# A change to a kernel

A Trainium2 kernel in Tile for eight cores. Each change is traced through the code before it is run; then its result is given, and at the end why.

## The inputs

From the reference program:

~~~python
kernel_name = 'mk_adj_preln_d1_adj_r2_a7ce50'
_drawn_inputs = setup_float32
def setup_float32(seed: int=0):
    np.random.seed(seed)
    _w = jnp.asarray
    def _rec_inputs():
        import jax
        import jax.numpy as jnp
        _gk = jax.random.key(0)
        x = -0.0005207 + 1.001 * jax.random.normal(jax.random.fold_in(_gk, 1), (8192, 128), jnp.float32)
        _w = (1.0 + jnp.arange(8192, dtype=jnp.float32)) ** (-0.5)
        _w = _w / _w.mean()
        _pij = jnp.clip(0.000488281 * _w[:, None] * _w[None, :], 0.0, 1.0)
        _a = jax.random.uniform(jax.random.fold_in(_gk, 2), (8192, 8192)) < _pij
        _a = jnp.logical_or(_a, jnp.eye(8192, dtype=bool))
        _af = _a.astype(jnp.float32)
        _af = _af * jax.random.uniform(jax.random.fold_in(_gk, 3), (8192, 8192), jnp.float32, 0.05, 1)
        adj = _af
        return (x, adj)
    x, adj = _rec_inputs()
    def _L0_gnn_setup():
        import jax, jax.numpy as jnp
        import numpy as np
        N = 4096
        D_IN = 128
        D_OUT = 128
        key = jax.random.key(0)
        k1, k2, k3 = jax.random.split(key, 3)
        x = jax.random.normal(k1, (N, D_IN), dtype=jnp.float32)
        adj = jax.random.uniform(k2, (N, N), dtype=jnp.float32)
        W = jax.random.normal(k3, (D_OUT, D_IN), dtype=jnp.float32) * (1.0 / np.sqrt(D_IN))
        return {'x': x, 'adj': adj, 'W': W}
    _L0_gnn_all = _L0_gnn_setup()
    _L0_gnn_in = {k: v for k, v in _L0_gnn_all.items() if k in ('W',)}
    del _L0_gnn_all
    return {'x': x, 'adj': adj, 'L0_gnn_W': _L0_gnn_in['W']}
def setup_float32(seed=0):
    import zlib
    import numpy as np
    out = dict(_drawn_inputs(seed))
    spreads = {}
    factors = {}
    for name, (base, spread) in spreads.items():
        noise = np.random.default_rng([zlib.crc32(name.encode()), seed]).standard_normal(out[name].shape)
        drawn = base * np.exp(spread * noise) if base else spread * noise
        out[name] = jnp.asarray(drawn.astype(out[name].dtype))
    for name, factor in factors.items():
        out[name] = (out[name] * factor).astype(out[name].dtype)
    return out
def setup_inputs():
    return {k: jnp.asarray(v).astype(jnp.bfloat16) for k, v in setup_float32(0).items()}
~~~

## The kernel

This version passes the check below.

~~~python
import numpy as np
import concourse.bass as bass
import concourse.tile as tile
from concourse import mybir
from concourse.kernels.custom_comms.operand import get_peer_info
from concourse.libnrt import ArmIdentity
BF = mybir.dt.bfloat16
F32 = mybir.dt.float32
AF = mybir.ActivationFunctionType
ALU = mybir.AluOpType
ET = mybir.EngineType
GROUPS = [list(range(8))]
PE_SUMS = (0, 1, 2, 3)
CORE_OF = {ArmIdentity(k, n=128).logical: ArmIdentity(k, n=128).pa for k in range(128)}
def input_shard_spec():
    return {}
def kernel(tc, ins, outs):
    nc = tc.nc
    adj, x, W, out = ins["adj"], ins["x"], ins["L0_gnn_W"], outs[0]
    pid_sp = nc.sync.partition_id()
    pid_act = nc.scalar.partition_id()
    adj_v = adj.rearrange(
        "(a r kk ii par) (b c) -> r kk par a b ii c", a=4, r=8, kk=4, ii=32, par=2, b=4
    )
    x_v = x.rearrange(
        "(a r kk ii par) d -> r a ii kk (par d)", a=4, r=8, kk=4, ii=32, par=2
    )
    out_v = out.rearrange(
        "(a r kk ii par) d -> kk a ii r (par d)", a=4, r=8, kk=4, ii=32, par=2
    )
    ident_np = np.eye(128, dtype=np.float32)
    sel_np = np.tile(np.eye(32, dtype=np.float32), (4, 1))
    const_d = nc.inline_tensor(np.concatenate([ident_np, sel_np], axis=1))
    with (
        tc.sbuf_pool(name="sb", bufs=1) as sb,
        tc.sbuf_pool(name="natp", bufs=5) as natp,
        tc.psum_pool(name="ps", bufs=1) as ps,
    ):
        T = [sb.tile([128, 32, 4, 32], F32, name=f"T{n}") for n in range(8)]
        tsend = sb.tile([128, 8, 128], BF, name="tsend")
        tall = [sb.tile([128, 8, 128], BF, name=f"tall{g}") for g in range(8)]
        gath = [sb.tile([128, 8, 256], BF, name=f"gath{k}") for k in range(4)]
        R = sb.tile([128, 40], F32, name="R")
        cst = sb.tile([128, 160], F32, name="cst")
        identb = sb.tile([128, 128], BF, name="identb")
        onesb = sb.tile([128, 1], BF, name="onesb")
        zer = sb.tile([128, 256], BF, name="zer")
        xs = sb.tile([128, 8, 128], BF, name="xs")
        wsb = sb.tile([128, 128], BF, name="wsb")
        wT = sb.tile([128, 128], BF, name="wT")
        ssb = sb.tile([128, 8, 128], F32, name="ssb")
        h = sb.tile([128, 8, 128], BF, name="h")
        hT = sb.tile([128, 8, 128], BF, name="hT")
        sd = sb.tile([128, 8], F32, name="sd")
        stats = sb.tile([128, 8, 6], F32, name="stats")
        mv = sb.tile([128, 8, 2], F32, name="mv")
        rstd = sb.tile([128, 8], F32, name="rstd")
        nmr = sb.tile([128, 8], F32, name="nmr")
        eps = sb.tile([128, 1], F32, name="eps")
        dinv = sb.tile([128, 8], F32, name="dinv")
        junkA = sb.tile([128, 2048], BF, name="junkA")
        junkD = sb.tile([128, 2048], BF, name="junkD")
        orel = junkD[:].bitcast(F32).rearrange("p (n d) -> p n d", n=8)
        acc = [ps.tile([128, 2, 128], F32, name=f"acc{k}") for k in range(4)]
        def acc_of(n):
            return acc[n % 4][:, n // 4, :]
        sel = cst[:, 128:160]
        nc.gpsimd.dma_start(out=cst[:], in_=const_d[:, :])
        nc.gpsimd.dma_start(out=wsb[:], in_=W[:, :])
        def load_x(a):
            eng, pid = (nc.sync, pid_sp) if a % 2 == 0 else (nc.scalar, pid_act)
            eng.dma_start(
                out=xs[32 * a : 32 * a + 32].rearrange("p (kk pp) d -> p kk (pp d)", kk=4),
                in_=x_v[bass.ds(pid, 1), a].rearrange("o ii kk pd -> (o ii) kk pd"),
            )
        nc.vector.memset(eps[:], 1e-5)
        nc.vector.memset(onesb[:], 1.0)
        nc.vector.memset(zer[:], 0.0)
        shared = [t[:] for t in tall] + [t[:, 1:8, :] for t in gath]
        with tc.collective(replica_groups=GROUPS, shared_outs=shared, sems=12) as cc:
            with tc.manual_schedule(engines={ET.PE, ET.DVE, ET.Activation, ET.SP}):
                nats = {}
                def load(n, a):
                    t = natp.tile([128, 2048], BF, name="nat")
                    nats[n, a] = t
                    src = adj_v[bass.ds(pid_sp, 1), n // 2, n % 2, a].rearrange(
                        "o b ii c -> (o b) ii c")
                    pieces = 2 if (n, a) == (7, 3) else 1
                    w = 2048 // pieces
                    for q in range(pieces):
                        nc.sync.dma_start(out=t[:, q * w : q * w + w], in_=src[:, :, q * w : q * w + w])
                def tr(n, a):
                    nc.vector.transpose(
                        T[n][:, :, a, :],
                        nats[n, a][:].bitcast(F32).rearrange("p (k j) -> p k j", j=32),
                    )
                parts = {}
                def sum_on(eng, n, a, lo=0, hi=2048):
                    c = sum(len(v) for v in parts.values())
                    parts.setdefault((n, a), []).append(c)
                    src, col = nats[n, a][:, lo:hi], R[:, c : c + 1]
                    if eng is nc.vector:
                        nc.vector.tensor_scalar(junkD[:, lo:hi], src, 1.0, None, ALU.mult, ALU.add,
                                                accum_out=col)
                    else:
                        nc.scalar.activation(junkA[:, lo:hi], src, AF.Copy, accum_out=col)
                def digest(n, a):
                    if n in PE_SUMS:
                        tr(n, a)
                    elif a < 3:
                        tr(n, a)
                        sum_on(nc.scalar, n, a)
                    elif n < 7:
                        sum_on(nc.vector, n, a)
                        tr(n, a)
                    else:
                        sum_on(nc.scalar, n, a, 0, 1024)
                        sum_on(nc.scalar, n, a, 1024, 1408)
                        sum_on(nc.vector, n, a, 1408, 2048)
                def support():
                    nc.vector.tensor_copy(identb[:], cst[:, 0:128])
                    for n in range(8):
                        nc.vector.bn_stats(stats[:, n, :], xs[:, n, :])
                    for n in range(8):
                        nc.vector.bn_aggr(mv[:, n, :], stats[:, n, :])
                    nc.scalar.activation(rstd[:], mv[:, :, 1], AF.Sqrt, bias=eps[:])
                    nc.vector.reciprocal(rstd[:], rstd[:])
                    nc.vector.tensor_tensor(nmr[:], mv[:, :, 0], rstd[:], ALU.mult)
                    nc.vector.tensor_scalar(nmr[:], nmr[:], -1.0, None, ALU.mult)
                    for n in range(8):
                        nc.scalar.activation(
                            h[:, n, :], xs[:, n, :], AF.Relu,
                            bias=nmr[:, n : n + 1], scale=rstd[:, n : n + 1],
                        )
                    pw = ps.tile([128, 128], BF, name="pw", tag="m0")
                    nc.tensor.transpose(pw[:], wsb[:], identb[:])
                    nc.scalar.copy(wT[:], pw[:])
                    ph = ps.tile([128, 8, 128], BF, name="ph", tag="m1")
                    for n in range(8):
                        nc.tensor.transpose(ph[:, n, :], h[:, n, :], identb[:])
                    nc.scalar.copy(hT[:], ph[:])
                    for half in range(2):
                        psup = ps.tile([128, 4, 128], F32, name="psup", tag=f"m{2 * half}")
                        for q in range(4):
                            nc.tensor.matmul(psup[:, q, :], hT[:, 4 * half + q, :], wT[:],
                                             start=True, stop=True)
                        nc.scalar.copy(ssb[:, 4 * half : 4 * half + 4, :], psup[:])
                pdeg = {}
                def blocks(n):
                    return T[n][:].bitcast(BF).rearrange("p k a (ii par) -> p k par (a ii)", par=2)
                def deg_mm(n):
                    pd = ps.tile([128, 1], F32, name="pd", tag="m3")
                    pdeg[n] = pd
                    if n in PE_SUMS:
                        tb = blocks(n)
                        for k in range(32):
                            for par in range(2):
                                nc.tensor.matmul(pd[:], tb[:, k, par, :], onesb[:],
                                                 start=(k + par == 0), stop=(k + par == 32))
                        return
                    for a in range(4):
                        cols = parts[n, a]
                        for q, c in enumerate(cols):
                            nc.tensor.matmul(pd[32 * a : 32 * a + 32, :], sel, R[:, c : c + 1],
                                             start=q == 0, stop=q == len(cols) - 1)
                def deg_tail(n):
                    nc.scalar.activation(sd[:, n : n + 1], pdeg[n][:], AF.Sqrt, bias=1.0)
                    nc.vector.reciprocal(dinv[:, n : n + 1], sd[:, n : n + 1])
                    nc.vector.tensor_scalar(tsend[:, n, :], ssb[:, n, :],
                                            dinv[:, n : n + 1], None, ALU.mult)
                    inc = cc.remote_dma_broadcast_einops(
                        tall[n][:], tsend[:, n, :], remote_sem=cc.sems[n],
                        repeat="R p f -> S p R f")
                    cc.wait_inc(cc.sems[n], inc, acquire=[tall[n][:]])
                def init_acc():
                    for k in range(4):
                        nc.tensor.matmul(acc[k][:].rearrange("p a d -> p (a d)"), identb[:], zer[:],
                                         start=True, stop=False, skip_group_check=True)
                def pairs(n, g):
                    tb = blocks(n)
                    kk, par = g // 2, g % 2
                    for r in range(8):
                        nc.tensor.matmul(acc_of(n), tb[:, 4 * r + kk, par, :], tall[g][:, r, :],
                                         start=False, stop=False, skip_group_check=True)
                def own_term(n):
                    nc.tensor.matmul(acc_of(n), identb[:], tsend[:, n, :],
                                     start=False, stop=False, skip_group_check=True)
                def finish(n):
                    nc.scalar.activation(orel[:, n, :], acc_of(n), AF.Relu,
                                         scale=dinv[:, n : n + 1])
                    nc.vector.tensor_tensor(gath[n // 2][:, 0, 128 * (n % 2) : 128 * (n % 2) + 128],
                                            orel[:, n, :], xs[:, n, :], ALU.add)
                load(0, 0)
                for a in range(4):
                    load_x(a)
                for n in range(8):
                    for a in range(4):
                        if n or a:
                            load(n, a)
                support()
                init_acc()
                for n in range(8):
                    for a in range(4):
                        digest(n, a)
                        if n > 0 and n - 1 in PE_SUMS and a == 2:
                            deg_tail(n - 1)
                            own_term(n - 1)
                    if n == 7:
                        break
                    if n in PE_SUMS:
                        deg_mm(n)
                        for i in range(n):
                            pairs(i, n - 1)
                    else:
                        for i in range(n):
                            pairs(i, n - 1)
                        deg_mm(n)
                        deg_tail(n)
                        own_term(n)
                    for g in range(n):
                        pairs(n, g)
                for i in range(4):
                    pairs(i, 6)
                deg_mm(7)
                for i in range(4, 7):
                    pairs(i, 6)
                deg_tail(7)
                tr(7, 3)
                for g in range(4):
                    pairs(7, g)
                for i in range(2):
                    pairs(i, 7)
                    finish(i)
                for i in range(2, 6):
                    if i < 5:
                        pairs(7, i + 2)
                    pairs(i, 7)
                    finish(i)
                own_term(7)
                for i in (6, 7):
                    pairs(i, 7)
                    finish(i)
            for arm in tc.SwitchCoreId([ET.Pool, ET.SP], n=128):
                rank = arm.logical % 8
                for kp in range(4):
                    if rank == 0:
                        cc.wait_inc(cc.sems[8 + kp], 3 * 16 + 4 * 8, acquire=[gath[kp][:, 1:8, :]])
                        for a in range(4):
                            nc.sync.dma_start(out=out_v[kp, a], in_=gath[kp][32 * a : 32 * a + 32])
                    else:
                        to = get_peer_info(arm.pa, CORE_OF[arm.logical - rank])
                        cc.remote_dma(gath[kp][:, rank, :], gath[kp][:, 0, :],
                                      remote_sem=cc.sems[8 + kp], pid=to.peer_pid,
                                      routing_id=to.peer_routing_id, dma_engine_mask=to.peer_dma_mask)
~~~

## The check

Each version is built for the chip and then run in the instruction-level simulator with its race detector on. The run must end, and the outputs must be finite and agree with the reference within bounds. A version can fail by a data race, a semaphore race, a deadlock, NaN or inf, wrong values, a read of memory that it has not written, or a refusal by the build. The simulator fills memory that was never written with NaN and refuses most reads of bytes that still belong to an earlier tile. Tile gives a tile its slot at its first write; tiles of one tag take their slots in the order in which the code first writes them, while other ready work may be reordered; a deadlock over slots is found when the kernel is built.

## Change 1, to the kernel above

~~~diff
--- before.py
+++ after.py
@@ -33,7 +33,7 @@
     const_d = nc.inline_tensor(np.concatenate([ident_np, sel_np], axis=1))
     with (
         tc.sbuf_pool(name="sb", bufs=1) as sb,
-        tc.sbuf_pool(name="natp", bufs=5) as natp,
+        tc.sbuf_pool(name="natp", bufs=4) as natp,
         tc.psum_pool(name="ps", bufs=1) as ps,
     ):
         T = [sb.tile([128, 32, 4, 32], F32, name=f"T{n}") for n in range(8)]
@@ -107,6 +107,8 @@
                 def digest(n, a):
                     if n in PE_SUMS:
                         tr(n, a)
+                    elif n == 7 and a == 2:
+                        sum_on(nc.vector, n, a)
                     elif a < 3:
                         tr(n, a)
                         sum_on(nc.scalar, n, a)
@@ -205,39 +207,23 @@
                         if n > 0 and n - 1 in PE_SUMS and a == 2:
                             deg_tail(n - 1)
                             own_term(n - 1)
+                    deg_mm(n)
+                    if n not in PE_SUMS:
+                        deg_tail(n)
+                        if n < 7:
+                            own_term(n)
+                    for g in range(n - 1):
+                        pairs(n, g)
                     if n == 7:
                         break
-                    if n in PE_SUMS:
-                        deg_mm(n)
-                        for i in range(n):
+                    for i in range(n + 1):
+                        if n:
                             pairs(i, n - 1)
-                    else:
-                        for i in range(n):
-                            pairs(i, n - 1)
-                        deg_mm(n)
-                        deg_tail(n)
-                        own_term(n)
-                    for g in range(n):
-                        pairs(n, g)
-                for i in range(4):
+                tr(7, 2)
+                tr(7, 3)
+                own_term(7)
+                for i in range(8):
                     pairs(i, 6)
-                deg_mm(7)
-                for i in range(4, 7):
-                    pairs(i, 6)
-                deg_tail(7)
-                tr(7, 3)
-                for g in range(4):
-                    pairs(7, g)
-                for i in range(2):
-                    pairs(i, 7)
-                    finish(i)
-                for i in range(2, 6):
-                    if i < 5:
-                        pairs(7, i + 2)
-                    pairs(i, 7)
-                    finish(i)
-                own_term(7)
-                for i in (6, 7):
                     pairs(i, 7)
                     finish(i)
             for arm in tc.SwitchCoreId([ET.Pool, ET.SP], n=128):
~~~

### Trace

1. The hunks, in order.
 - `natp` goes from `bufs=5` to `bufs=4`: one slot fewer for tag `nat`, 128 x 2048 bf16, 4096 bytes per partition. SBUF shrinks.
 - `digest` gains `elif n == 7 and a == 2: sum_on(nc.vector, n, a)`. It touches `nats[7, 2]`, `junkD` and one column of `R`; the `tr(7, 2)` that this branch used to make is gone from there.
 - In the main loop, `deg_mm(n)` comes first for every n, with `deg_tail` and `own_term` for n of 4 and more. Then `pairs(n, g)` runs for g in `range(n - 1)`, then the break at 7, then `pairs(i, n - 1)` for i in `range(n + 1)`. This touches `T[n]`, `tall[g]`, the `acc` banks and the PSUM tag `m3`.
 - The tail becomes `tr(7, 2)`, `tr(7, 3)`, `own_term(7)`, then for each i `pairs(i, 6)`, `pairs(i, 7)`, `finish(i)`.

2. Can four slots stall the loads for ever? Loads are on SP, in order (0,0), (0,1), and so on. With four slots, `load(1, 0)` takes the slot of (0,0), whose only reader is `tr(0, 0)` on DVE. That sits behind `support()`, which needs `xs`. The four `load_x` calls are split: a = 0 and 2 on SP, 1 and 3 on Activation. On SP the order is `load(0, 0)`, x0, x2, then (0,1), (0,2), (0,3), then (1,0), so x0 and x2 are ahead of the first load that waits. A middle trip: `load(5, 0)` needs (4,0) released by `tr(4, 0)` and by its Activation sum, and neither depends on a later load. Last: tiles (7,0) to (7,3) occupy the four slots, and no load follows to want the slots of (7,2) and (7,3), which the late `tr` calls keep. No cycle.

3. Is each pair added exactly once? n = 0: no pairs, since `if n:` bars g = -1. n = 1: `range(0)` is empty, then (0,0) and (1,0). n = 4: (4,0), (4,1), (4,2), then (0..4, 3). n = 6: (6,0..4), then (0..6, 5). n = 7: (7,0..5), then break. Tail: (0..7, 6) and (0..7, 7). For row i up to 6, g up to i-2 comes from the row loop and g from i-1 to 5 from the column loop, then 6 and 7. Row 7 has 0..5, then 6 and 7. The count is 64 with no repeat, so the sums would not be short or doubled.

4. Is each `own_term` issued once? Rows 0..3 come inside `digest`'s loop at a = 2 of the next n; rows 4..6 follow their `deg_tail`; row 7 is in the tail, before `finish(0)`. All eight appear ahead of their `finish`.

5. Tag `m3`, one slot: does `deg_mm(n)` ever come before the last reader of the previous `pd` in code order? For n = 0, `deg_tail(0)` is at (1, a = 2) and `deg_mm(1)` follows that loop. For n = 3, `deg_tail(3)` is at (4, 2) and `deg_mm(4)` is after it. For n = 6, `deg_tail(6)` is immediate, then `deg_mm(7)`. In `support()`, `m0`, `m1` and `m2` are used, not `m3`. The slot is free each time.

6. `R` columns: n = 4, 5, 6 take four each, 12 in all; n = 7 takes one each for a = 0, 1, 2, and three for a = 3, giving 18 of 40. `parts[7, 2]` holds one column, written by DVE before `deg_mm(7)` reads it. The new operand is the `tensor_scalar` form already used for n = 4..6 at a = 3, with a bf16 SBUF source and an fp32 [128, 1] accumulator. `deg_mm(7)` reads only `sel` and `R`, so it needs nothing from `T[7]`.

7. Who writes `T[7]`, and before which read? `tr(n, a)` writes `T[n][:, :, a, :]`, one quarter per a. At n = 7 `digest` makes:
 - a = 0: `tr(7, 0)` and an Activation sum;
 - a = 1: `tr(7, 1)` and an Activation sum;
 - a = 2: the new branch, a DVE sum only;
 - a = 3: the `else` branch, three sums only.
 So after the digest loop, quarters 2 and 3 of `T[7]` have no writer in the code so far.

8. Next in the code come `deg_mm(7)`, `deg_tail(7)`, then `for g in range(n - 1): pairs(n, g)` with n = 7, which is g = 0..5. `pairs(7, 0)` has kk = 0, par = 0 and takes `tb[:, 4 * r + kk, par, :]` as the stationary operand. `blocks(7)` makes that last axis `(a ii)`, 4 x 32 = 128 columns, so every one of those matmuls reads a = 0, 1, 2 and 3. Columns 64 to 127 come from the quarters step 7 found unwritten.

9. Could `tr(7, 2)` and `tr(7, 3)` still get in first? They stand after the break, hence after all 48 matmuls of `pairs(7, 0..5)`. Dependencies are taken from the order in which the code makes the accesses, so the matmul's read has no earlier write of those quarters to wait for. Instead the two transposes become write-after-read accesses that wait for the matmuls. PE, DVE, Activation and SP are also under `tc.manual_schedule`. The removed code had `tr(7, 3)` before `for g in range(4): pairs(7, g)` and `tr(7, 2)` in `digest`; both orders are lost.

10. What do those bytes hold? `T` is eight separately named tiles in a pool with `bufs=1`, none of them rotated, and nothing else writes `T[7]`. They are memory never written, filled with NaN. The product would put NaN into rows 64 to 127 of `acc_of(7)`, as output partition equals stationary column, and `finish(7)` would carry the result on. The read itself precedes any such value.

11. Remaining places. `orel` aliases `junkD`: the new full-width sum writes `junkD` before any `finish`, so the code order and tracking cover it. `finish(i)` on Activation reads bank `acc[i % 4]` while PE goes on to `pairs(i + 1, 6)`, in a different bank; rows i and i+4 share a bank, and the Tile tracking serializes same-bank access between engines. The semaphores are untouched: `deg_tail` runs once per n, and the `gath` counts are as before.

12. Weighing. Slots, PSUM, pair coverage and semaphores close. One fault is certain on every schedule: `pairs(7, 0)` to `pairs(7, 5)` read the a = 2 and a = 3 quarters of `T[7]` before `tr(7, 2)` and `tr(7, 3)` write them. The forecast is a read of memory never written, with NaN in the accumulator as its consequence and the nearest alternative label.

Verdict before the run: it reads memory that it has not written, or goes out of bounds (chance of passing: 3 in 100).

### Result

The version read memory that it had not written, or went out of bounds.

~~~text
concourse.bass_interp.WorkerFailure: Worker process crashed during simulation: 1 (exit code 1), 2 (exit code 1), 3 (exit code 1), 4 (exit code 1), 5 (exit code 1), 6 (exit code 1), 7 (exit code 1), 8 (exit code 1)
Worker 1 raised RuntimeError: Attempt to read data for sbuf tensor T7_115 (id: 13) accessed memory that's partially uninitialized
(The other workers' errors are in this exception's `raised`, and on stderr.)
~~~

## Trying a fix

Steps 7 to 9 found this: sbuf tensor T7_115, reported partially uninitialized on worker 1, is `T[7]` without quarters 2 and 3. A repair must place both transposes before `pairs(7, 0)`; placing them after `deg_tail(7)` keeps the change's early sums and send.

~~~diff
--- before.py
+++ after.py
@@ -213,4 +213,7 @@
                         if n < 7:
                             own_term(n)
+                        else:
+                            tr(n, 2)
+                            tr(n, 3)
                     for g in range(n - 1):
                         pairs(n, g)
@@ -220,6 +223,4 @@
                         if n:
                             pairs(i, n - 1)
-                tr(7, 2)
-                tr(7, 3)
                 own_term(7)
                 for i in range(8):
~~~

All four quarters of `T[7]` now have a writer ahead of the first `pairs(7, g)`, so those matmuls wait for the transposes. No tile, column of `R` or semaphore count is added. Tiles (7,2) and (7,3) keep their slots a little longer, but no load follows. DVE waits in `deg_tail(7)` only for `deg_mm(7)`, which needs no late transpose. The remaining risk is a fault in the new pair order that the crash hid. Chance of passing: 90 in 100.

The patched version passed the check.

The run confirms the patched order, with `bufs=4` and the early (7,2) sum kept; no chip ran it. It cures the fault, giving up `pairs(7, 0)` to `pairs(7, 5)` ahead of the transposes. "keep their slots a little longer" is false against the failing version. "only for `deg_mm(7)`" omits Activation's `sd`.

## Why change 1 failed

The deciding rule is that a read waits only for writes that the code makes before it; a later write can only wait for that read. In the first kernel `tr(7, 2)` in `digest`, and `tr(7, 3)` ahead of `pairs(7, g)`, protected these lines.

A chip (not run) would be harmed too: it would multiply leftover SBUF bytes into rows 64 to 127 of `acc_of(7)`, and nothing recomputes them.

The trace in hindsight. Steps 7 and 8 decided it. Step 9 rightly found that the later transposes cannot come first in dependency order.

One false step. Step 1 says "with `deg_tail` and `own_term` for n of 4 and more"; the code has `if n < 7:` before `own_term(n)`, so there it runs for 4 to 6 only. Step 4 has it right.

Recounted and correct: 64 pairs, 18 columns of `R`, 48 matmuls. The passing run of the patched version keeps `bufs=4`, the new `digest` branch and the new pair order, which bears out the slots of step 2 and the operand form of step 6 for the checker. No second fault showed.

To carry over. When a change defers a write of part of a tile, such as `tr(7, 2)`, or brings a read forward, list every read that touches that part and needs the written value, and check that each comes after that write in code order, including loop trips that run before a break.
